# A change to a kernel

A Trainium2 kernel in raw Bass. Each change is traced through the code before it is run; then its result is given, and at the end why.

## The inputs

From the reference program:

~~~python
kernel_name = 'mk_seq_preln_d1_jaxref_r4_938cf9'
~~~

The reference program's inputs, by name, type and shape:

~~~text
L0_attn_hidden_states: float32 [8, 512, 512]
L0_attn_wq_a: float32 [384, 512]
L0_attn_q_norm_w: float32 [384]
L0_attn_wq_b: float32 [3072, 384]
L0_attn_wkv_a: float32 [192, 512]
L0_attn_kv_norm_w: float32 [128]
L0_attn_wkv_b: float32 [4096, 128]
L0_attn_wo: float32 [512, 2048]
L0_ffn_gate_w: float32 [512, 1536]
L0_ffn_up_w: float32 [512, 1536]
L0_ffn_down_w: float32 [1536, 512]
L0_ffn_gate_scale: float32 [1536]
L0_ffn_up_scale: float32 [1536]
L0_ffn_down_scale: float32 [512]
~~~

## The kernel

This version passes the check below. Parts that the changes do not touch are left out, as marked.

~~~python
from contextlib import ExitStack
import concourse.bass as bass
import numpy as np
from concourse import mybir
F32 = mybir.dt.float32
F16 = mybir.dt.float16
F8 = mybir.dt.float8e4
I32 = mybir.dt.int32
U16 = mybir.dt.uint16
ALU = mybir.AluOpType
ACT = mybir.ActivationFunctionType
AX_X = mybir.AxisListType.X
P = 128
B, S, H = 8, 512, 512
NH = 16
QL, KL = 384, 128
DN, DR, DV = 128, 64, 128
DQK = DN + DR
FF = 1536
NT = S // P
NK = H // P
NQ = QL // P
NF = FF // P
HR = DR // 2
EPS_LN = 1e-5
EPS_RMS = 1e-6
XS = 2.0**6
WS = 2.0**8
# ... lines 29 to 39 left out
NA = QL + KL + DR
# ... lines 41 to 51 left out
N_CT = NH + 1
CHUNK_ROT = 5
N_ROT = 2 * NT
N_ROT_FFN = 5
RSQRT_MAGIC = 0x5F3759DF
RSQRT_OPS = 12
RMS_N = RSQRT_OPS + 1
def build(nc, x, w_a, w_pe, w_nope, w_k, w_v, w_o, kv_norm_row, w_ffn, down_scale, consts, out):
    ctx = ExitStack()
    with ctx:
        def sb(name, shape, dt):
            return ctx.enter_context(nc.sbuf_tensor(name, shape, dt))
        def sem(name):
            return ctx.enter_context(nc.semaphore(name))
        WA = sb("WA", [P, 2, NK, QL + KL + DR], F16)
        WAB = sb("WAB", [P, 2, NH, QL], F16)
        WPE = sb("WPE", [P, 2, NQ, NH * DR], F16)
        WVO = sb("WVO", [P, NH, 2, H], F16)
        WFF = sb("WFF", [P, 3 * NK * FF], F16)
        W3 = WFF[:, :].rearrange("p (c w k f) -> p c w k f", c=NF, w=3, k=NK)
        WG, WU, WD = W3[:, :, 0], W3[:, :, 1], WFF[:, :].rearrange("p (c w d) -> p c w d", c=NF, w=3)[:, :, 2]
# ... lines 73 to 80 left out
        gsc, usc, ncol = const(NF), const(NF), const(NQ + 1)
        bn = sb("bn", [P, NT, 6], F32)
        mv = sb("mv", [P, NT, 2], F32)
# ... lines 84 to 95 left out
        arena = sb("arena", [P, ARENA_B // 4], F32)
        def carve(at, dt, *shape):
            size = {F32: 4, F16: 2, F8: 1, U16: 2}[dt]
            n = int(np.prod(shape))
            assert at % 4 == 0 and n * size % 4 == 0 and at + n * size <= ARENA_B, (at, shape)
            v = arena[:, at // 4:(at + n * size) // 4]
            if dt is not F32:
                v = v.bitcast(dt)
            if len(shape) == 1:
                return v
            names = "abcde"[:len(shape)]
            return v.rearrange(f"p ({' '.join(names)}) -> p {' '.join(names)}",
                               **{c: s for c, s in zip(names, shape)})
        at = [0]
# ... lines 110 to 116 left out
        PL = carve(o_pbuf + 16384, F16, 2, NT, S)
        XN2 = carve(o_pbuf, F32, NT, H)
# ... lines 119 to 143 left out
        QPE = carve(o_qpe, F16, NH, NT, 2 * DR)
# ... lines 145 to 147 left out
        o_pt = take(16384)
        PT = carve(o_pt, F16, 2, 2, NT, NT, P)
# ... lines 150 to 155 stand in the diff
        XR = carve(o_xr, F32, NT, H)
        XN = carve(o_xn, F32, NT, H)
        XT1 = carve(o_xn, F16, 2, NT, NK, P)
# ... lines 159 to 164 left out
        g_a = wff32[:, 0:NK * NA].rearrange("p (k n) -> p k n", k=NK)
# ... lines 166 to 181 left out
        bank = [ctx.enter_context(nc.psum_tensor(f"bank{i}", [P, 512], F32)) for i in range(4, 8)]
        SC = ctx.enter_context(nc.psum_tensor("scores", [P, 4, 512], F32))
        BQ, BC, BO, BT = bank
        OBANK = (BO, BT, BC, BO)
        OBANK_END = (BO, BT, BC, BQ)
        VBANK_END = ((BQ[:, :], BC[:, :]), (SC[:, 0], SC[:, 1]))
        RBANK = (BO[:, :], BT[:, :])
# ... lines 189 to 209 left out
        ld_x0 = [sem(f"ld_x0{t}") for t in range(NT)]
        ld_nope = [sem(f"ld_nope{q}") for q in range(4)]
        ld_o = [sem(f"ld_o{q}") for q in range(4)]
        class Chain:
            def __init__(self, eng, name, base):
                self.eng, self.sem, self.base, self.n = eng, s[name], base, 0
            def add(self, ins):
                self.n += 1
                ins.then_inc(self.sem, 1)
            def wait(self):
                self.eng.wait_ge(self.sem, self.base + self.n)
            def link(self, ins):
                self.add(ins)
                self.wait()
        def tile(t):
            return slice(t * P, (t + 1) * P)
# ... lines 226 to 234 left out
        def GBANK(c):
            return BO if c == 1 else BQ
        def UBANK(c):
# ... lines 238 to 264 stand in the diff
            sp.dma_start(g_pe[2], w_pe[:, 2]).then_inc(s["ld_pe"], 16)
            for q in range(4):
# ... lines 267 to 273 left out
            def rope_rows(i, par):
                if isinstance(i, int):
                    src = QPE[:, i].rearrange("p t d -> p (t d)")
                else:
                    src = QPE.rearrange("p h t d -> p (h t d)")[:, bass.ds(i * (NT * 2 * DR), NT * 2 * DR)]
                sp.sem_inc(s["turn"])
                sp.dma_start_transpose(Q1[:, par, :].rearrange("p (t q) -> p t q", t=NT), src).then_inc(q1_t[par], 16)
            def prob_rows_hi(g, par, half):
                two = slice(2 * half, 2 * half + 2)
# ... lines 283 to 286 left out
            def prob_rows_lo(g, par, half):
                two = slice(2 * half, 2 * half + 2)
# ... lines 289 to 305 left out
            def next_input(b):
# ... lines 307 to 310 left out
                for half in range(2):
                    two = slice(2 * half, 2 * half + 2)
                    sp.dma_start(XN[:, two], xb[bass.ds(b + 1, 1), :, two].rearrange("a p t d -> (a p) t d")).then_inc(
                        s["ld_x"], 16)
            def turn_input(b, p, stg):
                sp.wait_ge(s["xs"], (b + 1) * 2 * NT)
                for half in range(2):
                    two = slice(2 * half, 2 * half + 2)
# ... lines 319 to 321 left out
            def query_rows(a, half):
                two = slice(2 * half, 2 * half + 2)
# ... lines 324 to 338 left out
            def batch(b, last, first=False):
                base = b * NH
# ... lines 341 to 405 left out
        def _(pe):
            def absorbed_weights(m):
# ... lines 408 to 414 stand in the diff
                else:
                    pe.wait_ge(s["ab_cp"], (1, 6)[m - 10])
                dst = ab_step(m)[2]
                for i in range(4):
                    h = 4 * hq + i
                    r = pe.matmul(dst[:, tile(i)], lhsT=g_nope[:, h, tile(j)], rhs=g_k[:, h, :],
                                  start=True, stop=True)
                r.then_inc(s["ab_psum"], 1)
# ... lines 423 to 430 stand in the diff
                    pe.wait_ge(ld_o[h // 4], 16)
                pe.matmul(vo_step(h)[0], lhsT=g_v[:, h, :], rhs=g_o[:, h, :], start=True, stop=True).then_inc(s["vo_psum"], 1)
            def x_transposes(u, t, src):
                pe.wait_ge(s["xn"], u * NT + t + 1)
                for k in range(NK):
                    m = pe.transpose(SC[:, t, tile(k)], src[:, t, tile(k)], ident)
                m.then_inc(s["xtp"], 1)
            def latent(which, t, setup=False):
                xt = (lambda p, k: XT[:, p, k, tile(t)]) if setup else (lambda p, k: XT1[:, p, t, k, :])
                c0, c1 = (0, QL) if which == "q" else (QL, NA)
                dst = latent_banks(setup)[which][t][:, 0:c1 - c0]
# ... lines 442 to 444 left out
            def setup_latents():
                for t in range(NT):
# ... lines 447 to 452 stand in the diff
                half, t = n // NT, n % NT
                for j in range(NQ):
                    m = mul3(pe, dst, lambda p: QT[:, p, t, j, :],
                             lambda p: WPE[:, p, j, half * 512:(half + 1) * 512], j == 0, j == NQ - 1)
                m.then_inc(s["qpp"], 1)
            def setup_queries_and_keys():
                for m in range(8):
                    absorbed_weights(m)
                for n in range(NT):
# ... lines 462 to 473 stand in the diff
                absorb(1, 1)
                absorbed_weights(10)
            def rotated_ahead(a, n):
                if n == 0:
                    for half in range(2):
                        pe.wait_ge(qt_t[half], a * 32 + 32)
                elif n > 1:
                    pe.wait_ge(s["rot4"], a * N_ROT + n - 1)
                rotated(a, n, RBANK[n % 2])
# ... lines 483 to 492 left out
            def scores(b, pair, par):
# ... lines 494 to 496 left out
                for t in range(NT):
# ... lines 498 to 504 stand in the diff
                    pe.matmul(SC[:, t, :], lhsT=Q1[rows, par, tile(t)], rhs=KB[rows, :], start=True, stop=False)
                for t in range(NT):
                    dst = SC[:, t, :]
                    pe.matmul(dst, lhsT=Q1[:, par, tile(t)], rhs=KA[:, :], start=False, stop=False)
# ... lines 509 to 515 stand in the diff
                for j in range(NT):
                    pe.matmul(BC[:, :], lhsT=KV[:, 0, j, :], rhs=PT[:, par, 0, :, j, :], start=(j == 0), stop=False)
                    pe.matmul(BC[:, :], lhsT=KV[:, 1, j, :], rhs=PT[:, par, 0, :, j, :], start=False, stop=False)
# ... lines 519 to 526 stand in the diff
                    cols, two = slice(2 * half * P, 2 * half * P + 2 * P), slice(2 * half, 2 * half + 2)
                    for j in range(NT):
                        for m, (p, q) in enumerate(((0, 0), (1, 0), (0, 1))):
                            r = pe.matmul(dsts[half][:, cols], lhsT=KV[:, p, j, :], rhs=PT[:, par, q, two, j, :],
                                          start=(j == 0 and m == 0), stop=(j == NT - 1 and m == 2))
                    r.then_inc(s["ctp"], 1)
            def last_values(b):
# ... lines 534 to 542 stand in the diff
                        pe.wait_ge(s["ctl"], n)
                    pe.wait_ge(s["outr"], (b * NH + NH - 2) * NT + (t + 1 if k else 0))
                    mul3(pe, OBANK_END[t][:, :], lambda p: CT[:, p, tile(t)], lambda p: WVO[:, h, p, :], True,
                         True).then_inc(s["outp"], 1)
            def end_of_attention(b):
                final = NH // 2 - 1
                scores(b, final, 0)
                values(b, final - 1, 1)
                scores(b, final, 1)
# ... lines 552 to 560 stand in the diff
                    w = lambda p: WVO[:, h, p, :]
                else:
                    w = lambda p: WVO.rearrange("p h a n -> p (h a n)")[:, bass.ds(h * (2 * H) + p * H, H)]
                final = isinstance(h, int) and h == NH - 1
                n = b * N_CT + h + 1
                for t in range(NT):
# ... lines 567 to 572 left out
                    if t == 3:
                        pe.wait_ge(s["outr"], g * NT + 1)
                    mul3(pe, OBANK[t][:, :], lambda p: CT[:, p, tile(t)], w, True, True).then_inc(s["outp"], 1)
            def before(pair, par):
                return (pair, 0) if par else (pair - 1, 1)
            def head_step(b, pair, par, first=False, ahead=True, weights=False):
# ... lines 579 to 583 left out
                if weights and (pair * 2 + par + 2) % 4 == 0:
                    pe.wait_ge(s["ab_lo"], (pair * 2 + par + 2) // 4 * NQ)
# ... lines 586 to 589 left out
            def attention(b, last, first):
                base = b * NH
                pe.wait_ge(s["kt_t"], b * 32 + 32)
                if first:
                    scores(b, 0, 0)
                    absorbed_weights(11)
# ... lines 596 to 611 stand in the diff
                        head_step(b, i // 2, i % 2, weights=True)
# ... lines 613 to 624 left out
                lat = (b + 1) * (2 * NT)
                pe.wait_ge(s["xt1"], (b + 1) * 64)
                pe.wait_ge(s["qal"], base + NH)
# ... lines 628 to 636 left out
                ph = (base + NH - 1) * NT
                pe.wait_ge(s["ph"], ph + 1)
# ... lines 639 to 641 left out
                pe.wait_ge(s["ph"], ph + 2)
                latent("k", 1)
                pe.wait_ge(s["ph"], ph + 3)
                latent("q", 2)
                pe.wait_ge(s["lat"], lat + 2)
                latent("k", 2)
                pe.wait_ge(s["ph"], ph + 4)
                latent("q", 3)
                pe.wait_ge(s["outr"], ph + 2)
                latent("k", 3)
            def ffn(b, last, first):
                u = b + 1
# ... lines 654 to 675 stand in the diff
                        if c >= 2:
                            pe.wait_ge(s[freed], n if c > 2 else n - 1)
                        rounded(2 * c + (1 if freed == "gt" else 2))
                        for k in range(NK):
                            for p in range(2):
                                m = pe.matmul(dst[:, :], lhsT=w[:, c, k, :], rhs=XT[:, p, k, :],
                                              start=(k == 0 and p == 0), stop=(k == NK - 1 and p == 1))
                        m.then_inc(s["gu"], 1)
                def down(c):
# ... lines 685 to 687 left out
                    for t in range(NT):
                        for p in range(2):
                            m = pe.matmul(SC[:, t, :], lhsT=FU[:, c % 4, p, tile(t)], rhs=WD[:, c, :],
                                          start=(c == 0 and p == 0), stop=(c == NF - 1 and p == 1))
                        if c == NF - 1:
# ... lines 693 to 701 stand in the diff
                        if CHUNK_ROT <= c < CHUNK_ROT + N_ROT_FFN:
                            rotated_ahead(b + 1, c - CHUNK_ROT)
# ... lines 704 to 712 left out
                ffn(b, last, first)
# ... lines 714 to 720 stand in the diff
            batch(0, False, first=True)
            with pe.Fori(1, B - 1) as b:
# ... lines 723 to 725 left out
        def _(act):
            def absorbed_hi(m):
                act.wait_ge(s["ab_psum"], m + 1)
                _, _, src, dst, scale = ab_step(m)
                act.activation(dst(0), by_head(src), ACT.Copy, scale=scale).then_inc(s["w_hi"], 1)
            def absorbed_copy(m):
                act.wait_ge(s["ab_psum"], m + 1)
                _, _, src, _, scale = ab_step(m)
                act.activation(WST[m - N_AB_FIRST], src, ACT.Copy, scale=scale).then_inc(s["ab_cp"], 1)
            def output_hi(h):
                act.wait_ge(s["vo_psum"], h + 1)
                src, dst, scale = vo_step(h)
                act.activation(dst(0), src, ACT.Copy, scale=scale).then_inc(s["w_hi"], 1)
            def round_half(c):
                k, q = c % 2, f_set(c)
                if c == 0:
                    act.wait_ge(s["w_lo"], SETUP_N)
# ... lines 743 to 745 left out
                act.activation(f_b8[q], f_ring[q], ACT.Copy, scale=0.5, saturate=False).then_inc(s["f_b"], 1)
            def round_rest(c):
                k, q = c % 2, f_set(c)
                act.wait_ge(s["f_a"], c + 1)
                act.activation(WFF[:, c * FC:(c + 1) * FC], f_a8[q], ACT.Copy).then_inc(s["f_aw"], 1)
                act.wait_ge(s["f_b"], c + 1)
# ... lines 752 to 759 stand in the diff
            def latent(a, i, setup=False):
                which, t = latents_order(setup)[i]
                n, raw = (QL, QN[:, t, :]) if which == "q" else (KL, KRAW[:, t, :])
                src = latent_banks(setup)[which][t]
# ... lines 764 to 769 left out
                act.activation(raw, src[:, 0:QL if which == "q" else KL + DR], ACT.Copy).then_inc(s["lat"], 1)
# ... lines 771 to 783 left out
            def kpe_hi(a):
                act.wait_ge(s["kr"], a + 1)
                for half in range(2):
                    act.activation(KPN[:, :, half * DR:(half + 1) * DR], KR, ACT.Copy).then_inc(s["kph"], 1)
            def rot_hi(a, n):
                half, t = n // NT, n % NT
                act.wait_ge(s["rot"], a * 2 * N_ROT + 2 * n + 2)
                act.activation(QPE[:, half * 8:half * 8 + 8, t, DR * (t % 2):DR * (t % 2) + DR],
                               rot_buf(a, n).rearrange("p (h d) -> p h d", h=NH // 2), ACT.Copy).then_inc(s["qpeh"], 1)
            def rotation_weights_hi(j):
# ... lines 794 to 796 left out
                act.activation(WPE[:, 0, j, :], g_pe[j], ACT.Copy, scale=ncol[:, j:j + 1]).then_inc(s["w_hi"], 1)
            def setup_queries_and_keys():
                for i in range(NT):
                    latent(0, i, True)
                for j in range(2):
# ... lines 802 to 810 stand in the diff
                    queries_hi(0, t)
                absorbed_hi(1)
                absorbed_hi(2)
                for m in range(N_AB_FIRST, 8):
                    if m == 5:
                        act.wait_ge(s["w_lo"], N_A + N_PE)
# ... lines 817 to 827 left out
            def qa_hi(g, par):
                act.wait_ge(s["qap"], g + 1)
                act.activation(QA[:, par, 0, :], BQ[:, :], ACT.Copy, scale=QDOWN).then_inc(s["qah"], 1)
            def probs(g, par, first):
                for t in range(NT):
# ... lines 833 to 837 left out
                    act.activation(PH[:, par, t, :], SC[:, t, :], ACT.Exp, scale=EXP_SCALE,
                                   bias=shift[:, t:t + 1]).then_inc(s["ph"], 1)
# ... lines 840 to 849 left out
            def attention(b, last, first):
                base = b * NH
                if not first:
                    act.wait_ge(s["yo"], b * NT)
                probs(base, 0, True)
# ... lines 855 to 863 stand in the diff
                    probs(base + 1, 1, False)
                    rot_hi(b, N_ROT_FFN + 2)
# ... lines 866 to 892 left out
            def ffn(b, last, first):
# ... lines 894 to 928 left out
                if not last:
                    qa_hi((b + 1) * NH, 0)
                    qa_hi((b + 1) * NH + 1, 1)
            def batch(b, last, first=False):
# ... lines 933 to 945 stand in the diff
                batch(b, False)
            batch(B - 1, True)
        @block.vector
        def _(dve):
            def split_lo(dst, src, scale, hi):
                return dve.scalar_tensor_tensor(out=dst, in0=src, scalar=scale, in1=hi, op0=ALU.mult, op1=ALU.subtract)
            def weights_lo(n, src, dst, scale):
                dve.wait_ge(s["w_hi"], n + 1)
                split_lo(dst(1), src, scale, dst(0)).then_inc(s["w_lo"], 1)
# ... lines 955 to 971 left out
            def rsqrt(ch, v, n, eps, ops=range(RSQRT_OPS), at=0):
# ... lines 973 to 989 left out
            LN_N = 9 + RSQRT_OPS
            assert LN_N == 21
            def setup_stats():
                ch = Chain(dve, "ln_chain", 0)
                for t in range(NT):
                    dve.wait_ge(ld_x0[t], 16)
                    ch.add(dve.bn_stats(bn[:, t, :], XN[:, t, :]))
                ch.wait()
                ch.add(dve.memset(rs_t[:, 0:NT], 0.0))
                for t in range(NT):
                    ch.add(dve.bn_aggr(mv[:, t, :], bn[:, t, :]))
# ... lines 1001 to 1012 stand in the diff
            LN1_N = 22
            def next_norm(b, part):
# ... lines 1015 to 1021 left out
                if part < 2:
# ... lines 1023 to 1025 left out
                    ch.wait()
# ... lines 1027 to 1066 left out
            def rot_products(a, n, src):
                t = n % NT
                dve.wait_ge(s["qpp"], a * N_ROT + n + 1)
                if n >= 2:
                    dve.wait_ge(s["rot"], a * 2 * N_ROT + 2 * n - 2)
                pair = src.rearrange("p (h d two) -> p h d two", d=HR, two=2)
                for m, tab in enumerate((cosT, sinT)):
                    r = dve.tensor_tensor(
                        TRG[:, n % 2, m].rearrange("p (h d two) -> p h d two", d=HR, two=2), pair,
                        tab[:, t, :].unsqueeze(1).unsqueeze(3).broadcast_to((P, NH // 2, HR, 2)), ALU.mult)
                r.then_inc(s["rot4"], 1)
            def rot_lo(a, n):
                half, t = n // NT, n % NT
                heads = slice(half * 8, half * 8 + 8)
                dve.wait_ge(s["qpeh"], a * N_ROT + n + 1)
                hi, lo = (slice(DR * o, DR * o + DR) for o in (t % 2, 1 - t % 2))
                dve.tensor_tensor(QPE[:, heads, t, lo], rot_buf(a, n).rearrange("p (h d) -> p h d", h=NH // 2),
                                  QPE[:, heads, t, hi], ALU.subtract).then_inc(s["qpel"], 1)
            def output_lo(h):
                weights_lo(N_W + h, *vo_step(h))
# ... lines 1087 to 1092 stand in the diff
                setup_roots(1)
                rotation_weights_lo(0)
# ... lines 1095 to 1100 left out
                for m in range(N_AB_FIRST):
                    absorbed_lo(m)
# ... lines 1103 to 1109 stand in the diff
                rot_lo(0, 2)
                rot_lo(0, 3)
                cc.add(dve.scalar_tensor_tensor(out=usc, in0=usc, scalar=FS / (2 * XS * XS), in1=gsc, op0=ALU.mult,
                                                op1=ALU.mult))
                cc.wait()
                cc.link(dve.tensor_scalar(gsc, gsc, 0.5 / XS, None, ALU.mult))
                qa_lo(1, 1)
            def qa_lo(g, par):
                dve.wait_ge(s["qah"], g + 1)
                split_lo(QA[:, par, 1, :], BQ[:, :], QDOWN, QA[:, par, 0, :]).then_inc(s["qal"], 1)
            def maxima(g):
                for t in range(NT):
                    dve.wait_ge(s["sp"], NT * g + t + 1)
                    dve.tensor_reduce(mx[:, t:t + 1], SC[:, t, :], AX_X, ALU.max).then_inc(s["mxr"], 1)
                    dve.wait_ge(s["mxr"], NT * g + t + 1)
                    dve.tensor_scalar(shift[:, t:t + 1], mx[:, t:t + 1], -EXP_SCALE, LN_BOOST, ALU.mult,
                                      ALU.add).then_inc(s["shift"], 1)
            def sums_of_head(g, par):
                dve.wait_ge(s["ex"], NT * g + NT)
                dve.tensor_scalar(dsum[:], esum[:, par, :], KS * VS * CS, None, ALU.mult).then_inc(s["den"], 1)
                dve.wait_ge(s["den"], g + 1)
                dve.reciprocal(rden[:], dsum[:]).then_inc(s["rden"], 1)
            def context(n, cols, src=BC):
                dve.wait_ge(s["ctp"], n + 1)
                dve.tensor_scalar(CT[:, 0, cols], src[:, cols], CS, None, ALU.mult).then_inc(s["cth"], 1)
                dve.wait_ge(s["cth"], n + 1)
                split_lo(CT[:, 1, cols], src[:, cols], CS, CT[:, 0, cols]).then_inc(s["ctl"], 1)
            def add_out(g, t, banks=OBANK):
                if t == 0:
                    dve.wait_ge(s["rden"], g + 1)
                dve.wait_ge(s["outp"], g * NT + t + 1)
                dve.scalar_tensor_tensor(out=XR[:, t, :], in0=banks[t][:, :], scalar=rden[:, t:t + 1],
                                         in1=XR[:, t, :], op0=ALU.mult, op1=ALU.add).then_inc(s["outr"], 1)
# ... lines 1143 to 1167 left out
                    join_chunk(chunk)
            def attention(b, last, first):
# ... lines 1170 to 1187 stand in the diff
                    head_step(1, b, 1)
                    for n in range(N_ROT_FFN + 1, N_ROT):
                        rot_lo(b, n)
                start = 4 if first else 3
                for i in range(2, NH - 2 if last else NH):
# ... lines 1193 to 1214 stand in the diff
                    join_chunk(chunk_of(NH - 1))
                for half in range(2):
# ... lines 1217 to 1223 stand in the diff
                ch.add(dve.memset(rs_t[:, 0:NT], 0.0))
                for t in range(NT):
                    ch.add(dve.bn_aggr(mv[:, t, :], bn[:, t, :]))
                ch.wait()
# ... lines 1228 to 1234 stand in the diff
                    dve.wait_ge(s["th"], n + 1)
                    dve.scalar_tensor_tensor(out=GT[:, par, :], in0=TH[:, par, :], scalar=1.0, in1=GBANK(c)[:, :],
                                             op0=ALU.add, op1=ALU.mult).then_inc(s["gt"], 1)
                    dve.wait_ge(s["gt"], n + 1)
                    dve.wait_ge(s["gu"], 2 * n + 2)
# ... lines 1240 to 1273 left out
                if last:
                    for t in range(2, NT):
                        dve.wait_ge(s["yt"], b * NT + t + 1)
                        dve.tensor_tensor(XR[:, t, :], XR[:, t, :], YT[:, t], ALU.add).then_inc(s["yv"], 1)
                if not last:
# ... lines 1279 to 1297 stand in the diff
                batch(b, False)
            batch(B - 1, True)
        @block.gpsimd
# ... lines 1301 to 1307 stand in the diff
                pool.tensor_tensor(rq[:, :, 0], by_cos[:, :, 0], by_sin[:, :, 1], ALU.subtract).then_inc(s["rot"], 1)
                pool.tensor_tensor(rq[:, :, 1], by_sin[:, :, 0], by_cos[:, :, 1], ALU.add).then_inc(s["rot"], 1)
            def keys_rotate(a):
                pool.wait_ge(s["lat"], NT if isinstance(a, int) and a == 0 else (a + 1) * 2 * NT)
# ... lines 1312 to 1316 left out
                kc.wait()
# ... lines 1318 to 1320 left out
                kc.wait()
# ... lines 1322 to 1327 left out
            def head(g, par):
                for half in range(2):
                    if isinstance(g, int) and g == 0 and half == 1:
                        pool.wait_ge(s["ab_psum"], N_AB)
                    two = slice(2 * half, 2 * half + 2)
# ... lines 1333 to 1341 left out
            def absorbed_halves(m):
                pool.wait_ge(s["ab_cp"], m - N_AB_FIRST + 1)
                _, _, _, dst, _ = ab_step(m)
                pool.tensor_copy(dst(0), by_head(WST[m - N_AB_FIRST])).then_inc(s["ab_hi"], 1)
                pool.wait_ge(s["ab_hi"], m - N_AB_FIRST + 1)
                pool.tensor_tensor(dst(1), by_head(WST[m - N_AB_FIRST]), dst(0), ALU.subtract).then_inc(s["ab_lo"], 1)
            def next_norm(b, t, stg):
# ... lines 1349 to 1356 left out
                pool.tensor_copy(stg[:, 0, t, :], XN[:, t, :]).then_inc(s["xs"], 1)
                pool.wait_ge(s["xs"], n + 1)
                pool.tensor_tensor(stg[:, 1, t, :], XN[:, t, :], stg[:, 0, t, :], ALU.subtract).then_inc(s["xs"], 1)
            def attention(b, last, first):
                base = b * NH
                if not first:
                    rotate(b, N_ROT_FFN)
                start = 7
                stg = STG_FIRST if first else STG
# ... lines 1366 to 1376 stand in the diff
                    if first and 1 <= i <= NC_HEADS:
                        join_chunk(chunk_of(i))
# ... lines 1379 to 1426 left out
def kernel(**inputs):
# ... lines 1428 to 1431 left out
    def add(name, a):
        a = np.ascontiguousarray(a)
        arrays[name] = a
        args.append(nc.dram_tensor(name, a.shape, mybir.dt.from_np(a.dtype), kind="ExternalInput").ap())
# ... lines 1436 to 1448 left out
    gu = [rows(w[n]).reshape(P, NK, NF, P).transpose(0, 2, 1, 3).reshape(P, NF, 1, NK * P) for n in ("gate_w", "up_w")]
# ... lines 1450 to 1452 left out
    cols = [w[n].reshape(-1, P).T for n in ("gate_scale", "up_scale", "q_norm_w", "kv_norm_w")]
# ... lines 1454 to 1458 left out
~~~

## The check

Each version is built for the chip and then run in the instruction-level simulator with its race detector on. The run must end, and the outputs must be finite and agree with the reference within bounds. A version can fail by a data race, a semaphore race, a deadlock, NaN or inf, wrong values, a read of memory that it has not written, or a refusal by the build. The simulator fills memory that was never written with NaN and refuses most reads of bytes that still belong to an earlier tile.

## Change 1, to the kernel above

~~~diff
--- before.py
+++ after.py
@@ -150,6 +150,7 @@
         TRG = carve(o_pt + 8192, F32, 2, 2, S)
         QHL = carve(o_pt + 8192, F16, 2, NT, QL)
         ROT_FFN = carve(o_pt, F32, 2, S)
+        ROT_SETUP = carve(o_pt, F32, NT, S)
         ROT_HEADS = carve(o_xt, F32, 2, S)
         WST8 = carve(o_xr, F32, 8, S)
         XT = carve(o_xt, F16, 2, NK, S)
@@ -238,27 +239,30 @@
             return BT if c == 1 else BC
         def rot_buf(a, n):
             first = isinstance(a, int) and a == 0
-            if n < (NT if first else N_ROT_FFN):
+            if first and n < NT:
+                return ROT_SETUP[:, n]
+            if n < N_ROT_FFN:
                 return ROT_FFN[:, n % 2]
             return (ROT_FIRST if first else ROT_HEADS)[:, n % 2]
         block = ctx.enter_context(nc.Block())
-        N_A, N_PE, N_AB, N_AB_FIRST = NK, NQ, NH // 4 * NQ, NQ
+        N_A, N_PE, N_AB, N_AB_FIRST = 2 * NK, NQ, NH // 4 * NQ, NQ
         N_W = N_A + N_PE + N_AB_FIRST
         SETUP_N = N_W + N_VO_SETUP
         def ab_step(m):
             hq, j = m // NQ, m % NQ
-            dst = (BQ[:, :], BT[:, :], BC[:, :], BO[:, :], SC[:, 0], SC[:, 1], SC[:, 2], BQ[:, :], BT[:, :], BC[:, :],
+            dst = (BQ[:, :], BT[:, :], BC[:, :], BO[:, :], SC[:, 0], SC[:, 1], SC[:, 2], SC[:, 3], BT[:, :], BC[:, :],
                    BO[:, :], BT[:, :])[m]
             return hq, j, dst, lambda p: WAB[:, p, 4 * hq:4 * hq + 4, tile(j)], ncol[:, j:j + 1]
         def by_head(v):
             return v.rearrange("p (h n) -> p h n", h=4)
         def vo_step(h):
-            return (BC if h == 0 else BT)[:, :], lambda p: WVO[:, h, p, :], ncol[:, NQ:NQ + 1]
+            return (BC if h < 2 else BT)[:, :], lambda p: WVO[:, h, p, :], ncol[:, NQ:NQ + 1]
         @block.sync
         def _(sp):
-            for t in (0, 2):
+            for t in range(NT):
                 sp.dma_start(XN[:, t], x[0, tile(t)]).then_inc(ld_x0[t], 16)
             sp.dma_start(cst[:], consts).then_inc(s["ld_const"], 16)
+            sp.dma_start(g_a, w_a).then_inc(s["ld_a"], 16)
             sp.dma_start(g_kn, kv_norm_row.broadcast_to((P, KL))).then_inc(s["ld_k"], 16)
             sp.dma_start(g_k, w_k).then_inc(s["ld_k"], 16)
             sp.dma_start(g_pe01, w_pe[:, 0:2]).then_inc(s["ld_pe"], 16)
@@ -408,7 +412,7 @@
                 hq, j = ab_step(m)[:2]
                 if j == 0:
                     pe.wait_ge(ld_nope[hq], 16)
-                if m < 7:
+                if m < 8:
                     pe.wait_ge(s["lat"], m + 1)
                 elif m < 10:
                     pe.wait_ge(s["w_lo"], N_A + N_PE + m - 6)
@@ -423,8 +427,10 @@
             def output_weights(h):
                 if h == 0:
                     pe.wait_ge(s["ld_v"], 16)
-                if h <= 1:
-                    pe.wait_ge(s["ab_cp"], 7 + 2 * h)
+                if h == 0:
+                    pe.wait_ge(s["ab_cp"], 7)
+                if h == 1:
+                    pe.wait_ge(s["w_lo"], N_W + 1)
                 if h > 1:
                     pe.wait_ge(s["outr"], (h - 2) * NT + 2)
                 if h % 4 == 0:
@@ -447,6 +453,7 @@
                     pe.wait_ge(s["xth"], t + 1)
                     pe.wait_ge(s["xtl"], t + 1)
                     latent("k", t, True)
+                pe.wait_ge(s["w_lo"], N_A)
                 for t in range(NT):
                     latent("q", t, True)
             def rotated(a, n, dst):
@@ -462,12 +469,10 @@
                     if n % 2 == 0:
                         pe.wait_ge(qt_t[n // 2], 32)
                     if n == 0:
-                        pe.wait_ge(s["lat"], 2 * NT)
-                    else:
-                        pe.wait_ge(s["ab_cp"], n + 1)
-                    rotated(0, n, SC[:, (n + 3) % NT, :])
+                        pe.wait_ge(s["w_lo"], N_A + N_PE)
+                    pe.wait_ge(s["ab_cp"], n + 2)
+                    rotated(0, n, SC[:, n, :])
                 pe.wait_ge(s["w_lo"], N_W)
-                pe.wait_ge(s["ab_cp"], 5)
                 absorb(0, 0)
                 absorbed_weights(8)
                 absorbed_weights(9)
@@ -498,7 +503,7 @@
                     if not (isinstance(pair, int) and pair == 0 and par == 0):
                         pe.wait_ge(s["ph"], g * NT + (t - NT + 1))
                     elif isinstance(b, int) and b == 0:
-                        pe.wait_ge(s["rot4"], (t + 1) % NT + 1)
+                        pe.wait_ge(s["rot4"], t + 1)
                     else:
                         pe.wait_ge(s["yt"], b * NT + (t - NT + 1))
                     rows = slice(DR * (t % 2), DR * (t % 2) + DR)
@@ -509,7 +514,9 @@
                     mul3(pe, dst, lambda p: QA[:, par, p, tile(t)], lambda p: KT[:, p, :], False, True).then_inc(s["sp"], 1)
             def values(b, pair, par):
                 g, n = b * NH + pair * 2 + par, b * N_CT + pair * 2 + par
-                if not (isinstance(g, int) and g == 0):
+                if isinstance(g, int) and g == 0:
+                    pe.wait_ge(s["w_lo"], SETUP_N)
+                else:
                     pe.wait_ge(s["outr"], g * NT)
                 for half in range(2):
                     pe.wait_ge(p_t[par][half], (b * (NH // 2) + pair + 1) * 32)
@@ -519,8 +526,8 @@
                     m = pe.matmul(BC[:, :], lhsT=KV[:, 0, j, :], rhs=PT[:, par, 1, :, j, :], start=False,
                                   stop=(j == NT - 1))
                 m.then_inc(s["ctp"], 1)
-            def values_by_halves(b, par, dsts, ready=()):
-                for half in range(2):
+            def values_by_halves(b, par, dsts, ready=(), halves=range(2)):
+                for half in halves:
                     pe.wait_ge(p_t[par][half], (b + 1) * (NH // 2) * 32)
                     if half < len(ready):
                         pe.wait_ge(*ready[half])
@@ -534,9 +541,9 @@
                 pe.wait_ge(s["outr"], (b * NH + NH - 1) * NT)
                 values_by_halves(b, 1, (BC, BQ), ((s["outr"], (b * NH + NH - 1) * NT),
                                                   (s["lat"], (b + 1) * (2 * NT) + 2)))
-            def end_project_out(b, k):
+            def end_project_out(b, k, half):
                 h = NH - 2 + k
-                for t in range(NT):
+                for t in (2 * half, 2 * half + 1):
                     if t % 2 == 0:
                         n = b * N_CT + NH - 2 + 2 * k + t // 2 + 1
                         pe.wait_ge(s["cth"], n)
@@ -552,9 +559,13 @@
                 project_out(b, final - 1, 1)
                 ph = (b * NH + NH - 1) * NT
                 values_by_halves(b, 0, VBANK_END[0], ((s["qal"], b * NH + NH), (s["outr"], (b * NH + NH - 2) * NT - 1)))
-                end_project_out(b, 0)
-                values_by_halves(b, 1, VBANK_END[1], ((s["ph"], ph + 1), (s["ph"], ph + 2)))
-                end_project_out(b, 1)
+                last = ((s["ph"], ph + 1), (s["ph"], ph + 2))
+                end_project_out(b, 0, 0)
+                values_by_halves(b, 1, VBANK_END[1], last, (0,))
+                end_project_out(b, 0, 1)
+                end_project_out(b, 1, 0)
+                values_by_halves(b, 1, VBANK_END[1], last, (1,))
+                end_project_out(b, 1, 1)
             def project_out(b, pair, par):
                 g, h = b * NH + pair * 2 + par, pair * 2 + par
                 if isinstance(h, int):
@@ -596,16 +607,17 @@
                     output_weights(0)
                     pe.wait_ge(s["ab_cp"], 8)
                     rotated_ahead(b, NT)
-                    output_weights(1)
                     absorb(2, base + 2)
-                    pe.wait_ge(s["w_lo"], SETUP_N)
+                    pe.wait_ge(s["ab_cp"], 9)
                     rotated_ahead(b, N_ROT_FFN)
                 else:
                     rotated_ahead(b, N_ROT_FFN)
                     scores(b, 0, 0)
                     absorb(2, base + 2)
-                for n in range(N_ROT_FFN + 1, N_ROT):
-                    rotated_ahead(b, n)
+                rotated_ahead(b, N_ROT_FFN + 1)
+                if first:
+                    output_weights(1)
+                rotated_ahead(b, N_ROT_FFN + 2)
                 head_step(b, 0, 1)
                 if first:
                     for i in range(2, NH - 2):
@@ -654,22 +666,18 @@
                 def rounded(n):
                     if first:
                         pe.wait_ge(s["f_free"], n)
-                for t in range(NT):
-                    if not last:
-                        pe.wait_ge(s["lat"], (b + 1) * (2 * NT) + (3, 4, 5, 7)[t])
-                    x_transposes(u, t, XN2)
-                def first_gate_up():
-                    for c0, c1 in ((0, 2 * P), (2 * P, S)):
-                        pe.wait_ge(s["xth"], u * NT + c1 // P)
-                        pe.wait_ge(s["xtl"], u * NT + c1 // P)
-                        rounded(2)
-                        for w, dst in ((WG, BQ), (WU, BC)):
-                            for k in range(NK):
-                                for p in range(2):
-                                    m = pe.matmul(dst[:, c0:c1], lhsT=w[:, 0, k, :], rhs=XT[:, p, k, c0:c1],
-                                                  start=(k == 0 and p == 0), stop=(k == NK - 1 and p == 1))
-                            if c0:
-                                m.then_inc(s["gu"], 1)
+                def half_gate_up(half, c):
+                    c0, c1 = 2 * half * P, 2 * half * P + 2 * P
+                    pe.wait_ge(s["xth"], u * NT + c1 // P)
+                    pe.wait_ge(s["xtl"], u * NT + c1 // P)
+                    rounded(2)
+                    for w, dst in ((WG, GBANK(c)), (WU, UBANK(c))):
+                        for k in range(NK):
+                            for p in range(2):
+                                m = pe.matmul(dst[:, c0:c1], lhsT=w[:, c, k, :], rhs=XT[:, p, k, c0:c1],
+                                              start=(k == 0 and p == 0), stop=(k == NK - 1 and p == 1))
+                        if half:
+                            m.then_inc(s["gu"], 1)
                 def gate_up(c):
                     n = b * NF + c
                     for w, dst, freed in ((WG, GBANK(c), "gt"), (WU, UBANK(c), "ft")):
@@ -693,9 +701,32 @@
                             m.then_inc(s["dn"], 1)
                     if c < NF - 1:
                         m.then_inc(s["dn"], 1)
-                first_gate_up()
+                def keep_warm(n, dst):
+                    for _ in range(n):
+                        pe.matmul(dst, lhsT=WG[:, 0, 0, :], rhs=WD[:, 0, :], start=True, stop=True)
+                if last:
+                    pe.wait_ge(s["ph"], B * NH * NT)
+                    keep_warm(9, SC[:, 2])
+                    for t in range(2):
+                        x_transposes(u, t, XN2)
+                    keep_warm(7, SC[:, 3])
+                    half_gate_up(0, 1)
+                    pe.wait_ge(s["outr"], B * NH * NT)
+                    half_gate_up(0, 0)
+                    for t in range(2, NT):
+                        x_transposes(u, t, XN2)
+                    keep_warm(6, SC[:, 0])
+                    half_gate_up(1, 0)
+                    half_gate_up(1, 1)
+                else:
+                    for t in range(NT):
+                        pe.wait_ge(s["lat"], (b + 1) * (2 * NT) + (3, 4, 5, 7)[t])
+                        x_transposes(u, t, XN2)
+                    half_gate_up(0, 0)
+                    half_gate_up(1, 0)
                 for c in range(1, NF):
-                    gate_up(c)
+                    if c > 1 or not last:
+                        gate_up(c)
                     if c >= 2:
                         down(c - 2)
                     if not last:
@@ -714,7 +745,7 @@
             pe.wait_ge(s["ld_const"], 16)
             for t in range(NT):
                 x_transposes(0, t, XN)
-            pe.wait_ge(s["w_lo"], N_A)
+            pe.wait_ge(s["w_lo"], NK)
             setup_latents()
             pe.wait_ge(s["k_scaled"], 1)
             setup_queries_and_keys()
@@ -752,8 +783,10 @@
                 if c >= 2:
                     act.wait_ge(s["f_free"], c - 1)
                 act.activation(f_b16[k], f_b8[q], ACT.Copy, scale=2.0).then_inc(s["f_bw"], 1)
-            def x_hi(u):
-                for t in range(NT):
+            def down_weights_hi(k, cols):
+                act.activation(WA[:, 0, k, cols], g_a[:, k, cols], ACT.Copy, scale=WS).then_inc(s["w_hi"], 1)
+            def x_hi(u, tiles=range(NT)):
+                for t in tiles:
                     act.wait_ge(s["xtp"], u * NT + t + 1)
                     act.activation(XT[:, 0, :, tile(t)], SC[:, t, :].rearrange("p (k n) -> p k n", k=NK), ACT.Copy,
                                    scale=XS).then_inc(s["xth"], 1)
@@ -802,9 +835,9 @@
                     rotation_weights_hi(j)
                     latent(0, NT + j, True)
                 kv_hi(0)
-                kpe_hi(0)
                 latent(0, NT + 2, True)
                 latent(0, NT + 3, True)
+                kpe_hi(0)
                 rotation_weights_hi(2)
                 absorbed_hi(0)
                 for t in range(NT):
@@ -855,9 +888,10 @@
                 if first:
                     absorbed_copy(11)
                     output_hi(0)
+                qa_hi(base + 2, 0)
+                if first:
                     rot_hi(0, NT)
                     output_hi(1)
-                qa_hi(base + 2, 0)
                 rot_hi(b, N_ROT_FFN)
                 if first:
                     rot_hi(b, N_ROT_FFN + 1)
@@ -933,13 +967,12 @@
                 attention(b, last, first)
                 x_hi(b + 1)
                 ffn(b, last, first)
-            for t in (1, 3):
-                act.dma_start(XN[:, t], x[0, tile(t)]).then_inc(ld_x0[t], 16)
-            act.dma_start(g_a, w_a).then_inc(s["ld_a"], 16)
             act.wait_ge(s["ld_a"], 16)
-            for k in range(N_A):
-                act.activation(WA[:, 0, k, :], g_a[:, k, :], ACT.Copy, scale=WS).then_inc(s["w_hi"], 1)
-            x_hi(0)
+            for k in range(NK):
+                down_weights_hi(k, slice(QL, NA))
+            for t in range(NT):
+                x_hi(0, (t,))
+                down_weights_hi(t, slice(0, QL))
             setup_queries_and_keys()
             batch(0, False, first=True)
             with act.Fori(1, B - 1) as b:
@@ -1001,12 +1034,12 @@
                 ch.wait()
                 rsqrt(ch, mv[:, :, 1], NT, EPS_LN)
                 assert ch.n == LN_N
-            def layer_norm(dst, src, u):
-                for t in range(NT):
+            def layer_norm(dst, src, tiles=range(NT)):
+                for t in tiles:
                     dve.tensor_scalar(dst[:, t, :], src[:, t, :], mv[:, t, 0:1], rs_y[:, t:t + 1], ALU.subtract,
                                       ALU.mult).then_inc(s["xn"], 1)
-            def x_lo(u):
-                for t in range(NT):
+            def x_lo(u, tiles=range(NT)):
+                for t in tiles:
                     dve.wait_ge(s["xth"], u * NT + t + 1)
                     split_lo(XT[:, 1, :, tile(t)], SC[:, t, :].rearrange("p (k n) -> p k n", k=NK), XS,
                              XT[:, 0, :, tile(t)]).then_inc(s["xtl"], 1)
@@ -1087,6 +1120,8 @@
             def absorbed_lo(m):
                 _, _, src, dst, scale = ab_step(m)
                 weights_lo(N_A + N_PE + m, by_head(src), dst, scale)
+            def down_weights_lo(n, k, cols):
+                weights_lo(n, g_a[:, k, cols], lambda p: WA[:, p, k, cols], WS)
             def rotation_weights_lo(j):
                 weights_lo(N_A + j, g_pe[j], lambda p: WPE[:, p, j, :], ncol[:, j:j + 1])
             def setup_queries_and_keys():
@@ -1103,7 +1138,7 @@
                 for half in range(2):
                     dve.wait_ge(qt_t[half], 32)
                 for n in range(NT):
-                    rot_products(0, n, SC[:, (n + 3) % NT, :])
+                    rot_products(0, n, SC[:, n, :])
                 rot_lo(0, 0)
                 rot_lo(0, 1)
                 qa_lo(0, 0)
@@ -1170,18 +1205,22 @@
                 base = b * NH
                 if first:
                     maxima(base)
+                    rot_products(0, NT, RBANK[0])
                     output_lo(0)
-                    rot_products(0, NT, RBANK[0])
+                    qa_lo(base + 2, 0)
+                    rot_products(b, N_ROT_FFN, RBANK[N_ROT_FFN % 2])
+                    rot_lo(0, NT)
+                    rot_products(b, N_ROT_FFN + 1, RBANK[(N_ROT_FFN + 1) % 2])
                     output_lo(1)
-                    rot_lo(0, NT)
-                    rot_products(b, N_ROT_FFN, RBANK[N_ROT_FFN % 2])
+                    rot_products(b, N_ROT_FFN + 2, RBANK[N_ROT_FFN % 2])
+                    rot_lo(b, N_ROT_FFN)
                 else:
                     rot_products(b, N_ROT_FFN, RBANK[N_ROT_FFN % 2])
                     maxima(base)
-                qa_lo(base + 2, 0)
-                rot_products(b, N_ROT_FFN + 1, RBANK[(N_ROT_FFN + 1) % 2])
-                rot_lo(b, N_ROT_FFN)
-                rot_products(b, N_ROT_FFN + 2, RBANK[N_ROT_FFN % 2])
+                    qa_lo(base + 2, 0)
+                    rot_products(b, N_ROT_FFN + 1, RBANK[(N_ROT_FFN + 1) % 2])
+                    rot_lo(b, N_ROT_FFN)
+                    rot_products(b, N_ROT_FFN + 2, RBANK[N_ROT_FFN % 2])
                 if first:
                     head_step(1, b, 1, chunk=chunk_of(1), rot=N_ROT_FFN + 1)
                 else:
@@ -1193,22 +1232,57 @@
                     part = i - start if 0 <= i - start < 4 and not last else None
                     head_step(i, b, i % 2, ahead=i < NH - 2, chunk=chunk_of(i) if first else None, part=part,
                               weights=first, rot=N_ROT_FFN + 2 if first and i == 2 else None)
-            def last_of_attention(b, last, first):
+            def end_of_attention(b):
+                g, u, n = b * NH + NH - 1, b + 1, b * N_CT + NH - 1
+                cols = [slice(2 * half * P, 2 * half * P + 2 * P) for half in range(2)]
+                ch = Chain(dve, "ln_chain", u * LN_N)
+                def residual(t):
+                    add_out(g, t, OBANK_END)
+                def stats(t):
+                    dve.wait_ge(s["outr"], g * NT + t + 1)
+                    ch.add(dve.bn_stats(bn[:, t, :], XR[:, t, :]))
+                def norm(half):
+                    two = (2 * half, 2 * half + 1)
+                    ch.wait()
+                    for t in two:
+                        ch.add(dve.bn_aggr(mv[:, t, :], bn[:, t, :]))
+                    ch.wait()
+                    rsqrt(ch, mv[:, two[0]:two[1] + 1, 1], 2, EPS_LN, at=two[0])
+                    if half == 0:
+                        dve.wait_ge(s["pl"], (b + 1) * 2 * NH)
+                    layer_norm(XN2, XR, two)
+                maxima(g - 1)
+                sums_of_head(g - 2, 1)
+                context(n - 2, slice(0, S))
+                maxima(g)
+                for t in range(NT):
+                    add_out(g - 2, t)
+                sums_of_head(g - 1, 0)
+                for half in range(2):
+                    context(n - 1 + half, cols[half], VBANK_END[0][half])
+                for t in range(2):
+                    add_out(g - 1, t, OBANK_END)
+                context(n + 1, cols[0], VBANK_END[1][0])
+                for t in range(2, NT):
+                    add_out(g - 1, t, OBANK_END)
+                sums_of_head(g, 1)
+                residual(0)
+                residual(1)
+                stats(0)
+                context(n + 2, cols[1], VBANK_END[1][1])
+                stats(1)
+                norm(0)
+                residual(2)
+                residual(3)
+                x_lo(u, (0,))
+                stats(2)
+                x_lo(u, (1,))
+                stats(3)
+                norm(1)
+                x_lo(u, (2, 3))
+            def last_of_attention(b, first):
                 g, u = b * NH + NH - 1, b + 1
-                banks, vbanks, n = OBANK, (BC, BQ), b * N_CT + NH - 1
-                if last:
-                    maxima(g - 1)
-                    sums_of_head(g - 2, 1)
-                    context(n - 2, slice(0, S))
-                    maxima(g)
-                    for t in range(NT):
-                        add_out(g - 2, t)
-                    sums_of_head(g - 1, 0)
-                    for half in range(2):
-                        context(n - 1 + half, slice(2 * half * P, 2 * half * P + 2 * P), VBANK_END[0][half])
-                    banks, vbanks, n = OBANK_END, VBANK_END[1], n + 1
-                    for t in range(NT):
-                        add_out(g - 1, t, banks)
+                vbanks, n = (BC, BQ), b * N_CT + NH - 1
                 sums_of_head(g, 1)
                 if first:
                     clip_chunk(chunk_of(NH - 1))
@@ -1217,7 +1291,7 @@
                     context(n + half, slice(2 * half * P, 2 * half * P + 2 * P), vbanks[half])
                 ch = Chain(dve, "ln_chain", u * LN_N)
                 for t in range(NT):
-                    add_out(g, t, banks)
+                    add_out(g, t)
                     dve.wait_ge(s["outr"], g * NT + t + 1)
                     ch.add(dve.bn_stats(bn[:, t, :], XR[:, t, :]))
                 ch.wait()
@@ -1228,7 +1302,8 @@
                 rsqrt(ch, mv[:, :, 1], NT, EPS_LN)
                 assert ch.n == LN_N
                 dve.wait_ge(s["pl"], (b + 1) * 2 * NH)
-                layer_norm(XN2, XR, u)
+                layer_norm(XN2, XR)
+                x_lo(u)
             def ffn(b, last, first):
                 def tile_step(c):
                     n, par = b * NF + c, c % 2
@@ -1279,19 +1354,23 @@
                     qa_lo((b + 1) * NH + 1, 1)
             def batch(b, last, first=False):
                 attention(b, last, first)
-                last_of_attention(b, last, first)
-                x_lo(b + 1)
+                if last:
+                    end_of_attention(b)
+                else:
+                    last_of_attention(b, first)
                 ffn(b, last, first)
             setup_stats()
-            layer_norm(XN, XN, 0)
+            layer_norm(XN, XN)
+            for k in range(NK):
+                down_weights_lo(k, k, slice(QL, NA))
+            x_lo(0)
+            for k in range(NK):
+                down_weights_lo(NK + k, k, slice(0, QL))
             dve.wait_ge(s["ld_const"], 16)
             cc = Chain(dve, "c_cols", 0)
             cc.add(dve.tensor_scalar(ncol[:, 0:NQ], ncol[:, 0:NQ], WS, None, ALU.mult))
             cc.add(dve.tensor_scalar(ncol[:, NQ:NQ + 1], ncol[:, NQ:NQ + 1], VS, None, ALU.mult))
             cc.wait()
-            for k in range(N_A):
-                weights_lo(k, g_a[:, k, :], lambda p, k=k: WA[:, p, k, :], WS)
-            x_lo(0)
             setup_queries_and_keys()
             batch(0, False, first=True)
             with dve.Fori(1, B - 1) as b:
@@ -1301,7 +1380,7 @@
         def _(pool):
             def rotate(a, n):
                 pool.wait_ge(s["rot4"], a * N_ROT + n + 1)
-                if n >= 2:
+                if n >= 2 and not (isinstance(a, int) and a == 0 and n < NT + 2):
                     pool.wait_ge(s["qpel"], a * N_ROT + n - 1)
                 rq = rot_buf(a, n).rearrange("p (n two) -> p n two", two=2)
                 by_cos, by_sin = (TRG[:, n % 2, m].rearrange("p (n two) -> p n two", two=2) for m in range(2))
@@ -1366,11 +1445,14 @@
                 for i in range(NH):
                     head(base + i, i % 2)
                     if first and i == 1:
-                        absorbed_halves(11)
+                        for m in range(9, N_AB):
+                            absorbed_halves(m)
                     if first and i == 0:
-                        for n in range(NT, N_ROT):
-                            absorbed_halves(n + 3)
+                        rotate(b, NT)
+                        absorbed_halves(7)
+                        for n in range(NT + 1, N_ROT):
                             rotate(b, n)
+                        absorbed_halves(8)
                     elif i == 0:
                         for n in range(N_ROT_FFN + 1, N_ROT):
                             rotate(b, n)
~~~

### Trace

1. Hunks in order.
   - `ROT_SETUP` (8192 B at `o_pt`) joins `rot_buf`. `N_A` goes from 4 to 8. `ab_step(7)` moves from BQ to SC3, and `vo_step(1)` from BT to BC.
   - All x tiles and `g_a` are loaded by the sync queue.
   - PE waits change for absorbed weights, output weights, setup latents, rotated queries, scores and `values`.
   - The end of the last batch is split into halves on PE, and `half_gate_up` and `keep_warm` appear.
   - ACT and DVE split WA by columns and reorder setup and head 0.
   - DVE gains `end_of_attention`. Pool drops some `qpel` waits and moves `absorbed_halves`.

2. Space: `ROT_SETUP` is 4·512·4 = 8192 B. `TRG` and `QHL` start at `o_pt + 8192`, so there is no overlap with them. It covers `PT` par 0. Head 0's probabilities need scores, which need Q1, turned from QPE for all four tiles of heads 0..7, so `rot_hi`/`rot_lo` 0..3 come first by data. The rope-row wait itself is left out.

3. WA weights. ACT raises `w_hi` in the order four `QL:NA` pieces (1..4), four `0:QL` pieces (5..8), `WPE` (9..11), absorbed 0..2 (12..14). DVE uses n = 0..3, 4..7, `N_A + j` = 8..10, 11..13. These agree. PE waits `w_lo` NK = 4 before the k latents, which read only `QL:NA`, and `w_lo` 8 before the q latents. The columns ACT and DVE write meanwhile are disjoint.

4. Does setup deadlock? ACT's `x_hi(0,(t,))` needs `xtp`, which needs `xn` from DVE's layer norm, and that precedes every `w_hi` wait on DVE. DVE's `x_lo(0)` needs `xth`, and its second group needs `w_hi` 5..8. No cycle.

5. Setup banks.
   - m = 7 writes SC3 after `lat` 8. `rotated(0,n)` writes SC[n] after `ab_cp` n+2, which is the copy of m = 4+n (SC0..SC3). Products read SC[n], and `scores` waits `rot4` t+1 for SC[t].
   - BQ is needed by `absorb(0,0)` after `w_lo` N_W = 14, which includes absorbed 0 in BQ. m = 8 needs 13 (BT, m = 1) and m = 9 needs 14 (BC, m = 2).

6. Output weights. h = 0 writes BC after `ab_cp` 7 (m = 9 copied from BC). h = 1 writes BC after `w_lo` N_W+1, the end of `output_lo(0)`. `values` for head 0 waits `SETUP_N` before BC. `N_VO_SETUP` is in a left-out line. `rotated_ahead(5)` writes BT after `ab_cp` 9 (m = 11), so the old wait for h = 1 in BT is not needed.

7. Is there a cycle at head 0?
   - PE: scores, m = 11, h = 0, rotated 4, absorb 2, rotated 5, 6, h = 1, rotated 7.
   - ACT: copy 11, h = 0, qa 2, rot 4, h = 1, rot 5, rot 6.
   - DVE: maxima, products 4, lo h0, qa 2, products 5, lo 4, products 6, lo h1, products 7, lo 5.
   - Pool: head 0, rotate 4, halves 7, rotate 5, 6, 7.
   - Rotated 6 needs `rot4` 5, which is products 4. h = 1 needs `output_lo(0)`. Products 6 needs `rot` 10, which is rotate 4. Rotate 6 needs `qpel` 5, which is lo 4, and lo 4 follows products 5. Every edge points to finished work.

8. Pool's dropped waits: n = 2, 3 write fresh `ROT_SETUP` rows, and n = 4, 5 write fresh `ROT_FIRST` rows. n = 6, 7 still wait `qpel` 5, 6. `TRG` reuse is held by `rot >= 2n-2` on DVE. Where `ROT_FIRST` lies is left out. Halves 9 and 10 move after head 1, where 11 already ran; PE's `ab_lo` demand of 9 comes at the step with `pair*2+par` = 10, so there is time. XR/XN reload waits over the WST slots are left out.

9. Last batch, context counts with base b·17. Head 13 is 13, head 14 is 14 and 15, head 15 is 16 and 17. `end_project_out` waits 15, 16, 17, 18 for (k, half) in PE order, and DVE's contexts come in that order. Context 16 rewrites CT columns 0:256 after `add_out(g-1,0..1)` waited `outp`; Trainium skill page "TensorE: Matmul & The Clock Gate" states that matmuls start and complete in program order, so those reads are over. Context 17 rewrites 256:512 after `add_out(g-1,2..3)`.

10. Cycle there? `end(0,1)` needs context 15; `end(1,0)` needs context 16 and `outr` from `add_out(g-1,0..1)`, all ahead on DVE. Context 17 needs PE's half 1, issued after `end(1,0)`, and residual 0 and 1 need only `end(1,0)`. Residual 2 and 3 need `end(1,1)`, which needs context 17. It runs through.

11. Last feed-forward banks. `keep_warm` into SC2 and SC3 follows `ph` = 512, so all exps have read them, and the maxima came before. Transposes 0 and 1 into SC0 and SC1 wait `xn`, which DVE raises after contexts 16 and 17. `half_gate_up(0,1)` writes BO/BT after `xtl` u·4+2, which follows residuals 0 and 1. `half_gate_up(0,0)` writes BQ/BC after `outr` 512. `keep_warm` into SC0 follows `xth`/`xtl` u·4+2. Its operands are WFF weights, written batches earlier.

12. Accumulation: each half group closes before the next `start=True` in its bank. The Trainium skill's "PSUM — Partial Sum Buffer" says the first flag clears bits, not data, so the finished 0:256 columns survive. `gu` counts two for c = 0, then two for c = 1, matching `2n+2`. `gate_up(1)` is skipped only when last.

13. Norm in halves. Chain base u·21 = 168 agrees with eight earlier runs of 21. `stats` and `norm` together add 2+2+12 per half, 32 in all, exceeding LN_N with no later user printed. XN2 is written after `pl` is full and after context 17, so all `p_t` are in.

14. Does dropping `memset(rs_t[:, 0:NT], 0.0)` matter? The old count 9+12 included it, and the body of `rsqrt` is left out. If an op reads `rs_t` as zero after an earlier call left values there, the last batch would be wrong; if `rs_t` is written first or stays zero, nothing changes. The printed lines show neither. `at=two[0]` matches the `rs_y[:, t:t + 1]` read.

15. Weighing: no race, cycle or illegal operand is found in printed lines. The riskiest new access is `half_gate_up(0, 1)` into BO/BT, closed by its `xtl` wait behind residuals 0 and 1. The residual doubt is the missing `memset`, which would show as wrong values. The forecast is a pass.

Verdict before the run: it passes the check (chance of passing: 68 in 100).

### Result

The version failed with a data race.

~~~text
RaceCondition: Single-core race (core 0)
WRITE(arena) without proper synchronization with prior op WRITE(arena) that updates p_t00 to 16, but this WRITE only waited on p_t00 >= 0. The prior op is SDMA packets on HWDGE queue of SP (qSPDynamicHW) engines 0,1,2,3,4,5,6,7,8,9,10,11,12,13,14,15 (#30 on engine 0).
Prior Instruction I-104 :  SP DmaTransposeAnt out=[dt.float16@arena_set+46336:[[54528, 128], [128, 8], [1, 128]]] in=[dt.float16@arena_set+4096:[[54528, 128], [1, 1024]]] tile_src_rows=16 tile_src_cols=128  update:S[p_t00]+=16
Current Instruction I-10351 :  PL TensorTensor wait:S[rot4]>=5 out=[dt.float32@arena_set+23168:[[27264, 128], [2, 256]]] in=[dt.float32@arena_set+25216:[[27264, 128], [2, 256]], dt.float32@arena_set+25729:[[27264, 128], [2, 256]]] op=AluOpType.subtract  update:S[rot]++1
~~~

## Trying a fix

The message sets `rotate(0, NT)` on Pool against a transpose for head 0's probabilities. `rot4` >= 5 means n = 4. The current instruction reads fp32 offsets 25216 and 25729, which are `TRG[:, 0]` with its odd lane, so `o_pt` is at fp32 25216 - 2048 = 23168. It writes 23168. The prior DMA writes float16 46336, also byte 92672, for 2048 B: `PT` par 0. The old `rot_buf` bound was `NT if first else N_ROT_FFN`, which sent n = 4 of batch 0 to `ROT_FIRST`. The changed `if n < N_ROT_FFN:` catches it, since 4 < 5, and returns `ROT_FFN[:, 0]` at `o_pt`. Step 8 assumed `ROT_FIRST`. Pool writes there after `head`, with no wait on `p_t00`. A wait would still let `PT` be overwritten before `values` reads it, so the buffer choice must be restored. All printed users call `rot_buf`.

~~~diff
--- before.py
+++ after.py
@@ -242,5 +242,5 @@
             if first and n < NT:
                 return ROT_SETUP[:, n]
-            if n < N_ROT_FFN:
+            if not first and n < N_ROT_FFN:
                 return ROT_FFN[:, n % 2]
             return (ROT_FIRST if first else ROT_HEADS)[:, n % 2]
~~~

Batch 0 now uses `ROT_SETUP` for n = 0..3 and `ROT_FIRST` for n = 4..7; later batches keep their buffers. Rows 4 and 5 are then first uses, so Pool's dropped `qpel` waits fit, and 6 and 7 still wait for 5 and 6. No count or space total changes. Risks are the unseen place of `ROT_FIRST`, the dropped `memset` of `rs_t` and later races that the early stop hid. The repair itself is near certain, the rest less so. Chance of passing: 77 in 100.

The patched version passed the check.

The pass confirms that returning n = 4 of batch 0 to `ROT_FIRST` ends the overlap with `PT`, and no second fault showed; the patched version was not run on a chip. The patch cures the fault, adds no wait and gives up no part of the change. The run did not test Pool's dropped `qpel` waits or the dropped `memset` alone. The printed lines show no other place to mend.

## Why change 1 failed

Two live values need bytes of their own, or an order from the last use of one to the first write of the other. Before the change, the bound `NT if first else N_ROT_FFN` kept batch 0's n = 4 off `PT`, so no wait for the users of `PT` was needed there.

A chip can be harmed (not run): two live values share the bytes. The Trainium skill's DMA page lets the landing of a DMA be known only by its full semaphore count, so either the rotated query or the probabilities may be overwritten.

The trace in hindsight. Step 8 went wrong: "n = 4, 5 write fresh `ROT_FIRST` rows". That holds for 5 only. The branches of `rot_buf` were not run for n = 4 with `first` true, though the removed line, `n < (NT if first else N_ROT_FFN)`, stood beside the new ones and showed that batch 0 once stopped at 4.

Step 2 had already placed `o_pt` under `PT` par 0, but tested only `ROT_SETUP` against the probabilities. The bytes of n = 4 needed the same test, with Pool's printed order `head(base + i, i % 2)`, then `rotate(b, NT)`, and the `p_t` wait in `values`.

Step 7 followed semaphores for rotate 4 and did not ask where it writes. Step 15's finding of no race in the printed lines falls with step 8: `rot_buf`, `rotate` and the carve of `ROT_FFN` at `o_pt` are all printed. Step 14's doubt over the `memset` did not show as a failure in the patched version, which leaves that part of the change as it was.

To carry over. When a change splits the condition of a function that picks a buffer, evaluate the new branches at every boundary index, for both values of the flag, against the old condition, and check the live users of the bytes that any moved index now gets.
